# A change to a kernel

A Trainium2 kernel in raw Bass. Each change is traced through the code before it is run; then its result is given, and at the end why.

## The inputs

From the reference program:

~~~python
kernel_name = 'mk_vit_tower_d1_tok_img256_r4_616a53'
~~~

The reference program's inputs, by name, type and shape:

~~~text
x: float32 [32, 64, 64, 1]
L0_tok_p_w: float32 [32, 3]
L0_tok_p_b: float32 [32]
L0_tok_fw: float32 [4, 2, 32, 32, 12, 12, 2]
L0_tok_w1_w: float32 [4, 32, 32]
L0_tok_w1_b: float32 [4, 32]
L0_tok_w2_w: float32 [4, 32, 32]
L0_tok_w2_b: float32 [4, 32]
L0_tok_q1_w: float32 [4, 32]
L0_tok_q1_b: float32 [4]
L0_tok_q2_w: float32 [1, 4]
L0_tok_q2_b: float32 [1]
L0_attn_Wq: float32 [64, 512]
L0_attn_bq: float32 [512]
L0_attn_Wk: float32 [64, 512]
L0_attn_bk: float32 [512]
L0_attn_Wv: float32 [64, 512]
L0_attn_bv: float32 [512]
L0_attn_Wu: float32 [512, 64]
L0_attn_bu: float32 [64]
L0_ffn_Wq_pk: float32 [64, 512]
L0_ffn_pk_keys: float32 [2, 64, 8, 32]
L0_ffn_Wq: float32 [64, 512]
L0_ffn_keys_table: float32 [32768, 64]
L0_ffn_values_table: float32 [32768, 64]
L0_ffn_Wo: float32 [512, 64]
~~~

## The kernel

This version passes the check below. Parts that the changes do not touch are left out, as marked.

~~~python
from contextlib import ExitStack
import numpy as np
import concourse.bass as bass
from concourse import mybir
ALU = mybir.AluOpType
ACT = mybir.ActivationFunctionType
AX = mybir.AxisListType
F32 = mybir.dt.float32
U32 = mybir.dt.uint32
P = 128
B, S = 32, 64
C = 32
L = 4
M1 = 12
GB = 4
G = B // GB
HE = 8
K = 16
NK = 64
NKV = NK * NK
MID = 4
J = M1 * M1
XP = S // 2
BANK = 512
PAIRS = [(a, K // (a + 1)) for a in range(K)]
NC = sum(n for _, n in PAIRS)
RING = 4
PIECES = 2 * HE
FY, FX = 2 * 2 * M1, 3 * 2 * M1
PAD = 96
BIG = 1e30
LOWEST = -3e38
EPS = 1e-5
def shape_constants():
    one = np.zeros
    w = 2 * np.pi / S
    kx = np.concatenate([np.arange(M1), np.arange(S - M1, S)])
    y, ky = np.arange(S), np.arange(M1)
# ... lines 39 to 45 left out
    fx = one((S, 2, 3, 2 * M1))
# ... lines 47 to 76 left out
    iota = np.tile(np.arange(NC) * 1.0, (P, 1))
    parts = dict(fy=fyp, fx=fxp, iv=ivp, g=g.reshape(P, 2 * P), ident=np.eye(P), grid=grid.reshape(P, 3 * XP),
                 strict=strict, causal=causal, rows=rows, img=img, q2m=q2m, hoff=hoff, iota=iota)
    at, o = {}, 0
    for n, a in parts.items():
        at[n] = (o, a.shape[1])
        o += a.shape[1]
# ... lines 84 to 91 stand in the diff
ATT_DVE = ["k0", "k1", "k2", "k3", "shifted", "prob", "pT", "oT"]
def wait_apart(eng, sem, value, turns):
    eng.wait_ge(sem, value)
    if not isinstance(value, int):
        eng.sem_inc(turns, 1)
def reached(eng, sem, steps, name, turn, apart_from=None):
    value = turn * len(steps) + steps.index(name) + 1
    if apart_from is None:
        eng.wait_ge(sem, value)
    else:
        wait_apart(eng, sem, value, apart_from)
def strided(t, start, dims, rows=(0, P)):
    pitch = 1
    for n in t.shape[1:]:
# ... lines 106 to 112 stand in the diff
    def add(self, ins):
        ins.then_inc(self.sem, 1)
        self.n += 1
    def so_far(self, eng):
        eng.wait_ge(self.sem, self.turn * self.per + self.n)
    def so_far_apart(self, eng, turns):
        wait_apart(eng, self.sem, self.turn * self.per + self.n, turns)
    def close(self):
        assert self.n == self.per, (self.sem, self.n)
def build(nc, x, const, w2s, w1s, fw, b1, b2, w2q, q1t, q2c, q2b, wq, wk, wv, wu, bu, wpk, pk, wq2, wo, table, out):
    ctx = ExitStack()
    with ctx:
        def sb(name, n, dt=F32):
            return ctx.enter_context(nc.sbuf_tensor(name, [P, n], dt))
        def sem(name):
            return ctx.enter_context(nc.semaphore(name))
        cst = sb("cst", CONST.shape[1])
        def const_of(name, rows=(0, P)):
            o, n = CONST_AT[name]
            return cst[rows[0]:rows[1], o:o + n]
        ident = const_of("ident")
        w2_all, w1_all = sb("w2_all", L * C), sb("w1_all", L * P)
        w2_now, w1_now, q_now = sb("w2_now", C), sb("w1_now", P), sb("q_now", C)
# ... lines 136 to 142 stand in the diff
        img_in = sb("img_in", XP * GB)
        pixT = sb("pixT", XP * P)
        pix = sb("pix", XP * P)
        ux = sb("ux", M1 * P)
        uxT = sb("uxT", M1 * P)
        vk = sb("vk", 3 * 2 * J)
        modes = sb("modes", J * 16)
# ... lines 150 to 153 left out
        mid = sb("mid", 2 * BANK)
        hT = sb("hT", GB * S)
        h1, h2, h2p = sb("h1", 2 * S), sb("h2", 2 * S), sb("h2p", 2 * S)
# ... lines 157 to 168 stand in the diff
        cand2 = sb("cand2", HE * NC)
# ... lines 170 to 178 stand in the diff
        loaded, built, slots, gath = sem("loaded"), sem("built"), sem("slots_free"), [sem(f"gathered{i}") for i in range(RING)]
        memz = sem("zeroed")
        pe_turns, dve_turns, pool_turns = sem("pe_turns"), sem("dve_turns"), sem("pool_turns")
# ... lines 182 to 194 stand in the diff
        r_full, r_act, r_dve = sem("relu_full"), sem("relu_act"), sem("relu_dve")
        l1_full, l1_act, l1_dve = sem("last_full"), sem("last_act"), sem("last_dve")
        pe_step, act_step, dve_step = sem("pe_step"), sem("act_step"), sem("dve_step")
# ... lines 198 to 204 stand in the diff
            return (strided(ux, t * 32, [(2, 16), (P, M1), (1, 2)]),
# ... lines 206 to 212 stand in the diff
        def mixT_tile(k):
            r = (0, 4 * M1)
# ... lines 215 to 219 left out
        def pixT_tile(t):
            return (strided(pixT, (t // 2 * 8 + t % 2) * P, [(2 * P, 4), (1, P)]),
# ... lines 222 to 232 stand in the diff
                     (w1_all[:, :], w1s)]
            assert len(loads) == N_LOADS
# ... lines 235 to 250 left out
        def _(pe):
            def mm(out_, lhsT, rhs, start=True, stop=True, **kw):
                return nc.tensor.matmul(out_, lhsT, rhs, start=start, stop=stop, **kw)
            def turned(out_, in_, rows=P):
                return nc.tensor.transpose(out_, in_, ident[0:rows, 0:rows])
            def pix_tile(c, bank, sem_):
                for i in range(4):
                    xp = 4 * c + i
                    last = turned(ps[:, bank, i * P:(i + 1) * P], pixT[:, xp * P:(xp + 1) * P])
                last.then_inc(sem_, 1)
            def mid_layer(weights, last):
                for c in range(8):
                    q = c % 4
                    ins = mm(ps[32 * q:32 * q + 32, c // 4, :], weights, pix[:, c * BANK:(c + 1) * BANK],
                             start=False, stop=last, skip_group_check=True)
                return ins
            def layer(n):
                for xp in range(XP):
                    t, i = divmod(xp, 8)
                    ins = mm(ps[:, 2 + t, i * FY:i * FY + PAD], pixT[:, xp * P:(xp + 1) * P], const_of("fy"))
                    if i == 7:
# ... lines 272 to 306 stand in the diff
                            comp = (0, 2, 1, 0)[2 * ro + ri]
                            slot = 2 * half + ri
                            for b in range(GB):
                                r = slice(32 * b, 32 * b + 32)
# ... lines 311 to 319 stand in the diff
                        ins = mm(ps[32 * q:32 * q + 32, 6 + kx // 6, at:at + 16], fw_now[:, j * C:(j + 1) * C],
# ... lines 321 to 328 stand in the diff
                                 mixed[:, (kyi * GB + b) * 48:(kyi * GB + b + 1) * 48], w1_now[:, :])
                    ins.then_inc(e_full, 1)
# ... lines 331 to 348 left out
                for t in range(8):
# ... lines 350 to 353 left out
                        pe.wait_ge(r_dve, n * 4 + 1)
                    mm(ps[:, (6, 7, 2, 3, 4, 5, 6, 7)[t], :], cst[:, o + p * P:o + (p + 1) * P],
# ... lines 356 to 368 stand in the diff
                        pe.wait_ge(l1_act, g * 4 + 1)
# ... lines 370 to 373 left out
                mid_layer(q_all[:, L * C:(L + 1) * C], True).then_inc(pe_step, 1)
# ... lines 375 to 387 left out
            def attention(i, turn):
                at, steps = att[i], ATT_PE[i]
                X, W = ((xT, wq_s), (xT2p, wq2_s))[i]
                for t in range(4):
                    for h in (2 * t, 2 * t + 1):
# ... lines 393 to 411 stand in the diff
                    for b in range(GB):
                        for h2 in range(2):
                            h = 2 * hp + h2
                            c = h * GB * S + b * S
# ... lines 416 to 421 stand in the diff
                    if k % 4 == 3:
# ... lines 423 to 425 left out
                for hp in range(4):
                    for bp in range(2):
                        for h2 in range(2):
                            for b2 in range(2):
                                r = slice(S * b2, S * b2 + S)
# ... lines 431 to 437 stand in the diff
                reached(pe, at["act"], ATT_ACT[i], "oT", turn)
                reached(pe, at["dve"], ATT_DVE, "oT", turn)
# ... lines 440 to 466 stand in the diff
                   skip_group_check=True)
            for k, s in enumerate([0] + list(range(L + 1, 2 * L + 1))):
                ins = mm(ps[:, 2, 0:MID], w2q_s[0:C + 1, s * P:(s + 1) * P], q1_s[0:C + 1, :],
# ... lines 470 to 485 stand in the diff
                return nc.scalar.activation(out_, in_, func, **kw)
            def bank(b, n=BANK, rows=(0, P)):
# ... lines 488 to 514 stand in the diff
                    act.wait_ge(f_full, n * 3 + k + 1)
                    copy(*zx_tile(k)).then_inc(f_act, 1)
                for t in (1, 3):
                    act.wait_ge(t3_full, n * 4 + t + 1)
                    copy(zxT[:, t * BANK:(t + 1) * BANK], bank(2 + t)).then_inc(t3_act, 1)
# ... lines 520 to 527 stand in the diff
                    copy(pix[:, c * BANK:(c + 1) * BANK], bank((2, 3, 4, 5, 6, 7, 2, 3)[c])).then_inc(l1_act, 1)
                reached(act, pe_step, PE_STEPS, "mid", g)
                copy(mid[:, :], ps[:, 0:2, :].rearrange("p a b -> p (a b)"), ACT.Relu).then_inc(act_step, 1)
            def deviation(g, i):
                reached(act, dve_step, DVE_STEPS, f"var{i}", g)
                nc.scalar.activation(rs[:, 0:2], rs[:, 2:4], ACT.Sqrt).then_inc(act_step, 1)
                reached(act, pe_step, PE_STEPS, f"x{i}", g)
                copy((xT, xT2)[i - 1][0:S, :], bank(6, 256, (0, S))).then_inc(act_step, 1)
            def attention(i, turn):
                at = att[i]
                for t in range(4):
                    reached(act, at["pe"], ATT_PE[i], f"q{t}", turn)
                    copy(qT[:, t * BANK:(t + 1) * BANK], bank(2 + t, BANK, (0, S)), scale=float(S) ** -0.5).then_inc(at["act"], 1)
# ... lines 541 to 578 stand in the diff
            v = nc.vector
            def bank(b, n=BANK, rows=(0, P)):
                return ps[rows[0]:rows[1], b, 0:n]
            def relu(out_, in_):
                return v.tensor_scalar(out_, in_, 0.0, None, ALU.max)
            def piece(k, turn):
                slot = k % RING
                dve.wait_ge(gath[slot], (turn * (PIECES // RING) + k // RING + 1) * K * 16)
                rows = strided(ring, slot * K * P, [(P, K), (1, P)])
                v.tensor_tensor(rows, rows, strided(wts, k * K, [(1, K), (0, P)]), ALU.mult).then_inc(piece_seq, 1)
# ... lines 589 to 621 stand in the diff
                m = strided(mixT, 0, [(C, GB), (1, C)], (0, 1))
                v.tensor_tensor(m, m, strided(b1_all, l * C, [(0, GB), (1, C)], (0, 1)), ALU.add).then_inc(e_dve, 1)
# ... lines 624 to 627 left out
                for t in (0, 2):
                    dve.wait_ge(t3_full, n * 4 + t + 1)
                    v.tensor_copy(zxT[:, t * BANK:(t + 1) * BANK], bank(2 + t)).then_inc(t3_dve, 1)
# ... lines 631 to 637 stand in the diff
                dve.wait_ge(img_sem, 16 * (g + 1))
# ... lines 639 to 644 left out
            def normalise(h, i, g, seq):
# ... lines 646 to 667 left out
                ins.then_inc(dve_step, 1)
            def attention(i, turn):
# ... lines 670 to 676 stand in the diff
                seq.add(v.tensor_tensor(rows, strided(ps, 4 * BANK, [(S, 16), (1, S)]),
# ... lines 678 to 681 left out
                v.tensor_tensor(rows, rows, strided(red, 0, [(1, 16), (0, S)]), ALU.subtract).then_inc(at["dve"], 1)
# ... lines 683 to 690 left out
                v.tensor_tensor(rows, rows, strided(red, 32, [(1, 16), (0, S)]), ALU.mult).then_inc(at["dve"], 1)
                reached(dve, at["pe"], ATT_PE[i], "pT1", turn)
                v.tensor_copy(pT[:, BANK:2 * BANK], bank(7)).then_inc(at["dve"], 1)
                reached(dve, at["pe"], ATT_PE[i], "o", turn)
# ... lines 695 to 712 stand in the diff
                seq.add(ins)
# ... lines 714 to 739 left out
                for h in range(HE):
                    ins = v.match_replace(rest[h], top[:, h * K:h * K + 8], score[h], LOWEST)
# ... lines 742 to 747 stand in the diff
                seq.add(ins)
# ... lines 749 to 751 left out
                seq.add(ins)
# ... lines 753 to 792 stand in the diff
                reached(dve, pe_step, PE_STEPS, "image", g)
# ... lines 794 to 799 left out
                ins.then_inc(dve_step, 1)
                reached(dve, pe_step, PE_STEPS, "h1", g)
# ... lines 802 to 831 stand in the diff
                ins = v.memset(o[S:S + 1, :], 1.0)
# ... lines 833 to 839 stand in the diff
            v.tensor_scalar(q2blk[:, :], const_of("q2m"), q2_s[:, 0:1], None, ALU.mult)
            dve.wait_ge(qall_pe, 1)
            for s in range(L + 1):
# ... lines 843 to 857 stand in the diff
        @block.gpsimd
        def _(pool):
            with pool.Fori(0, G) as g:
                for k in range(PIECES):
                    if k % HE == 0:
                        pool.wait_ge(idx_ready, g * 2 + k // HE + 1)
# ... lines 864 to 880 left out
    w2s = z(C, L, C)
    w2s[0:3, 0], w2s[3, 0] = a["tok_p_w"].T, a["tok_p_b"]
    w2s[:, 1:] = a["tok_w2_w"][:L - 1].transpose(2, 0, 1)
    laid["w2s"] = _np.tile(w2s.reshape(C, L * C), (4, 1))
# ... lines 885 to 890 left out
    b2 = z(2, C, L, GB, 2, 2)
# ... lines 892 to 894 left out
    w2q = z(C + 1, 2 * L + 1, GB, C)
# ... lines 896 to 929 left out
~~~

## The check

Each version is built for the chip and then run in the instruction-level simulator with its race detector on. The run must end, and the outputs must be finite and agree with the reference within bounds. A version can fail by a data race, a semaphore race, a deadlock, NaN or inf, wrong values, a read of memory that it has not written, or a refusal by the build. The simulator fills memory that was never written with NaN and refuses most reads of bytes that still belong to an earlier tile.

## Change 1, to the kernel above

~~~diff
--- before.py
+++ after.py
@@ -84,8 +84,8 @@
     return at, np.ascontiguousarray(np.concatenate(list(parts.values()), 1), dtype=np.float32)
 CONST_AT, CONST = shape_constants()
 PE_STEPS = ["mid", "image", "h1", "x1", "x2", "qpk", "sims0", "sims1"]
-ACT_STEPS = ["mid", "sd1", "x1", "sd2", "x2", "qpk", "sims0", "exp0", "sims1", "exp1"]
-DVE_STEPS = ["image", "h1", "var1", "xn1", "h2", "var2", "xn2", "top0", "top1"]
+ACT_STEPS = ["mid", "sd1", "x1", "sd2", "x2", "qpk", "sims0", "sims1"]
+DVE_STEPS = ["image", "h1", "var1", "xn1", "h2", "var2", "xn2"]
 ATT_PE = [["q0", "q1", "q2", "q3", "k0", "k1", "k2", "k3", "v0", "v1", "scores", "pT0", "pT1", "o", "y"],
           ["q0", "q1", "q2", "q3", "k0", "k1", "k2", "k3", "scores", "pT0", "pT1", "o", "y"]]
 ATT_ACT = [["q0", "q1", "q2", "q3", "v0", "v1", "exp", "pT", "oT"], ["q0", "q1", "q2", "q3", "exp", "pT", "oT"]]
@@ -106,7 +106,8 @@
         pitch *= n
     return bass.AP(tensor=t, offset=start + rows[0] * pitch,
                    ap=[[pitch, rows[1] - rows[0]]] + [[a, b] for a, b in dims])
-DVE_SEQ = 64
+DVE_SEQ = 21
+RANK_SEQ = 54
 class Steps:
     def __init__(self, sem, per, turn):
         self.sem, self.per, self.turn, self.n = sem, per, turn, 0
@@ -136,7 +137,7 @@
         q_all = sb("q_all", (L + 1) * C)
         fw_now = sb("fw_now", J * C)
         b1_all, b2_all = sb("b1_all", L * C), sb("b2_all", L * 16)
-        w2q_s, q1_s, q2_s, q2b_s, q2blk = sb("w2q_s", (2 * L + 1) * P), sb("q1_s", MID), sb("q2_s", 1), sb("q2b_s", 1), sb("q2blk", 16)
+        q1_s, q2_s, q2b_s, q2blk = sb("q1_s", MID), sb("q2_s", 1), sb("q2b_s", 1), sb("q2blk", 16)
         wq_s, wk_s, wv_s, wpk_s, wq2_s = (sb(n, HE * S) for n in ("wq_s", "wk_s", "wv_s", "wpk_s", "wq2_s"))
         wu_s, wo_s, bu_s = sb("wu_s", 4 * S), sb("wo_s", 4 * S), sb("bu_s", S)
         pk_s = sb("pk_s", 4 * 4 * NK)
@@ -157,12 +158,12 @@
         zero = sb("zero", C)
         stat, mv, rs, xn = sb("stat", 12), sb("mv", 4), sb("rs", 10), sb("xn", 2 * S)
         xT, xT2, xT2p = sb("xT", GB * S), sb("xT2", GB * S), sb("xT2p", GB * S)
-        qT, kT = pixT[0:S, 0:HE * GB * S], pixT[0:S, HE * GB * S:2 * HE * GB * S]
-        vv = sb("vv", 2 * HE * S)
+        qT, kT = pix[0:S, 0:HE * GB * S], pix[0:S, HE * GB * S:2 * HE * GB * S]
+        vv = mid
         sc, pT, oT = zxT, ux, uxT
         red = sb("red", 48)
-        qpk = sb("qpk", 4 * GB * S)
-        sims, sims2, oneh = ux, uxT, pix
+        qpk = pix
+        sims, sims2, oneh = sb("sims", 4 * HE * NK), sb("sims2", 2 * HE * NK), sb("oneh", HE // 4 * K * NC)
         vi = sb("vi", 2 * 2 * HE * K)
         iu = sb("iu", 2 * HE * K, U32)
         cand = sb("cand", 2 * HE * NC)
@@ -170,9 +171,9 @@
         top, pos, posf = sb("top", HE * K), sb("pos", HE * K, U32), sb("posf", HE * K)
         found, den = sb("found", HE * K), sb("den", 2 * HE)
         idx = sb("idx", 2 * HE * K, U32)
-        idx1n = sb("idx1n", HE * K, U32)
-        wts, wts1n = sb("wts", 2 * HE * K), sb("wts1n", HE * K)
+        wts = sb("wts", 2 * HE * K)
         ring = sb("ring", RING * K * P)
+        w2q_s = ring
         kv = sb("kv", 2 * HE * P)
         res = sb("res", 2 * S)
         ps = ctx.enter_context(nc.psum_tensor("ps", [P, 8, BANK], F32))
@@ -182,13 +183,13 @@
         qall_pe = sem("qall_pe")
         img_sem, img_done = sem("image_in"), sem("image_ready")
         fw_sem, staged = sem("fw_in"), sem("layer_weights")
-        a_full, a_act, a_dve = sem("ux_full"), sem("ux_act"), sem("ux_dve")
-        t1_full, t1_act, t1_dve = sem("pix_full"), sem("pix_act"), sem("pix_dve")
-        t2_full, t2_act, t2_dve = sem("uxT_full"), sem("uxT_act"), sem("uxT_dve")
-        v_full, v_act, v_dve = sem("vk_full"), sem("vk_act"), sem("vk_dve")
+        a_full, a_act = sem("ux_full"), sem("ux_act")
+        t1_full, t1_act = sem("pix_full"), sem("pix_act")
+        t2_full, t2_act = sem("uxT_full"), sem("uxT_act")
+        v_full, v_act = sem("vk_full"), sem("vk_act")
         q_full = sem("mid_layer")
         c_full, c_done, c_seq = sem("modes_full"), sem("modes_done"), sem("modes_seq")
-        m_full, m_act, m_dve = sem("mixed_full"), sem("mixed_act"), sem("mixed_dve")
+        m_full, m_act = sem("mixed_full"), sem("mixed_act")
         e_full, e_act, e_dve, e_seq = sem("mixT_full"), sem("mixT_act"), sem("mixT_dve"), sem("mixT_seq")
         f_full, f_act, f_dve = sem("zx_full"), sem("zx_act"), sem("zx_dve")
         t3_full, t3_act, t3_dve = sem("zxT_full"), sem("zxT_act"), sem("zxT_dve")
@@ -198,7 +199,8 @@
         att = [dict(pe=sem(f"att{i}_pe"), act=sem(f"att{i}_act"), dve=sem(f"att{i}_dve")) for i in range(2)]
         piece_seq, idx_ready = sem("piece_seq"), sem("idx_ready")
         att_seq = [sem("att0_seq"), sem("att1_seq")]
-        dve_seq, end_seq = sem("dve_seq"), sem("end_seq")
+        dve_seq, rank_seq = sem("dve_seq"), sem("rank_seq")
+        top_ready, exp_done = sem("top_ready"), sem("exp_done")
         saved, out_ready, stored = sem("saved"), sem("out_ready"), sem("stored")
         N_LOADS = 18
         def ux_tile(t):
@@ -206,7 +208,7 @@
                     strided(ps, (2 + t) * BANK, [(2 * M1, 16), (2, M1), (1, 2)]))
         def vk_tile(t):
             return (strided(vk, t * 6, [(1, 6), (J, 6), (M1, M1)]),
-                    strided(ps, (5 + t) * BANK, [(FX, 6), (M1, 6), (1, M1)]))
+                    strided(ps, (2 + t) * BANK, [(FX, 6), (M1, 6), (1, M1)]))
         def mixed_tile(t):
             return (strided(mixed, t * 24, [(4, 6), (48, 12), (1, 4)]),
                     strided(ps, (6 + t) * BANK, [(48, 6), (4, 12), (1, 4)]))
@@ -222,11 +224,11 @@
                     strided(ps, (6, 7, 2, 3, 4, 5, 6, 7)[t] * BANK, [(P, 4), (1, P)]))
         def oT_tile(b2):
             return (strided(oT, b2 * S, [(P, 2), (2 * P, 4), (1, S)]),
-                    strided(ps, b2 * BANK, [(4 * S, 2), (S, 4), (1, S)]))
+                    strided(ps, (2 + b2) * BANK, [(4 * S, 2), (S, 4), (1, S)]))
         block = ctx.enter_context(nc.Block())
         @block.sync
         def _(sp):
-            loads = [(cst[:, :], const), (w2_all[:, :], w2s), (b2_all[0:2 * C, :], b2), (w2q_s[0:C + 1, :], w2q),
+            loads = [(cst[:, :], const), (w2_all[:, :], w2s), (b2_all[0:2 * C, :], b2), (w2q_s[0:C + 1, 0:(2 * L + 1) * P], w2q),
                      (q1_s[0:C + 1, :], q1t), (q2_s[:, :], q2c), (q2b_s[:, :], q2b), (b1_all[0:1, :], b1),
                      (wq_s[0:S + 1, :], wq), (wk_s[0:S + 1, :], wk), (wv_s[0:S + 1, :], wv), (wpk_s[0:S + 1, :], wpk),
                      (wq2_s[0:S + 1, :], wq2), (wu_s[:, :], wu), (wo_s[:, :], wo), (bu_s[:, :], bu), (pk_s[:, :], pk),
@@ -272,35 +274,31 @@
                         ins.then_inc(a_full, 1)
                 pix_tile(0, 6, t1_full)
                 pix_tile(1, 7, t1_full)
-                pe.wait_ge(a_act, n * 2 + 2)
-                pe.wait_ge(a_dve, n * 2 + 2)
-                pix_tile(2, 2, t1_full)
-                pix_tile(3, 3, t1_full)
-                pe.wait_ge(t1_act, n * 4 + 1)
+                pe.wait_ge(a_act, n * 4 + 4)
                 for ky in range(M1):
                     t, i = divmod(ky, 4)
-                    ins = turned(ps[:, 4 + t, i * P:(i + 1) * P], ux[:, ky * P:(ky + 1) * P])
+                    ins = turned(ps[:, 2 + t, i * P:(i + 1) * P], ux[:, ky * P:(ky + 1) * P])
                     if i == 3:
                         ins.then_inc(t2_full, 1)
-                pe.wait_ge(t1_dve, n * 4 + 2)
-                pe.wait_ge(t1_act, n * 4 + 2)
-                pix_tile(4, 7, t1_full)
-                pix_tile(5, 2, t1_full)
-                pix_tile(6, 3, t1_full)
-                pe.wait_ge(t2_act, n * 2 + 2)
-                pe.wait_ge(t2_dve, n + 1)
-                pix_tile(7, 4, t1_full)
+                pix_tile(2, 5, t1_full)
+                pe.wait_ge(t1_act, n * 8 + 1)
+                pix_tile(3, 6, t1_full)
+                pe.wait_ge(t2_act, n * 3 + 3)
                 for ky in range(M1):
                     t, i = divmod(ky, 6)
-                    ins = mm(ps[:, 5 + t, i * FX:i * FX + PAD], uxT[:, ky * P:(ky + 1) * P], const_of("fx"))
+                    ins = mm(ps[:, 2 + t, i * FX:i * FX + PAD], uxT[:, ky * P:(ky + 1) * P], const_of("fx"))
                     if i == 5:
                         ins.then_inc(v_full, 1)
+                pe.wait_ge(t1_act, n * 8 + 2)
+                pix_tile(4, 7, t1_full)
+                pix_tile(5, 4, t1_full)
+                pe.wait_ge(t1_act, n * 8 + 4)
+                pix_tile(6, 6, t1_full)
+                pe.wait_ge(t1_act, n * 8 + 5)
+                pix_tile(7, 7, t1_full)
                 pe.wait_ge(staged, n * 3 + 3)
-                pe.wait_ge(t1_act, n * 4 + 4)
-                pe.wait_ge(t1_dve, n * 4 + 4)
-                mid_layer(q_now[:, :], False).then_inc(q_full, 1)
-                pe.wait_ge(v_act, n + 1)
-                wait_apart(pe, v_dve, n + 1, pe_turns)
+                pe.wait_ge(v_act, n * 2 + 2)
+                wait_apart(pe, t1_act, n * 8 + 6, pe_turns)
                 for ro in range(2):
                     for half in range(2):
                         for ri in range(2):
@@ -311,9 +309,12 @@
                                 ins = mm(ps[32 * slot:32 * slot + 32, 2 + b, ro * J:(ro + 1) * J], w2_now[r, :],
                                          vk[r, (2 * comp + half) * J:(2 * comp + half + 1) * J], skip_group_check=True)
                 ins.then_inc(c_full, 1)
+                pe.wait_ge(t1_act, n * 8 + 8)
+                mid_layer(q_now[:, :], False).then_inc(q_full, 1)
                 pe.wait_ge(fw_sem, n * 16 + 16)
-                pe.wait_ge(c_done, n + 1)
                 for kx in range(M1):
+                    if kx % 6 == 0:
+                        pe.wait_ge(c_done, n * 2 + kx // 6 + 1)
                     for ky in range(M1):
                         j, q = kx * M1 + ky, ky % 4
                         at = ((kx % 6) * 3 + ky // 4) * 16
@@ -321,8 +322,7 @@
                                  modes[:, j * 16:(j + 1) * 16], skip_group_check=True)
                     if kx % 6 == 5:
                         ins.then_inc(m_full, 1)
-                pe.wait_ge(m_act, n + 1)
-                pe.wait_ge(m_dve, n + 1)
+                pe.wait_ge(m_act, n * 2 + 2)
                 for kyi in range(3):
                     for b in range(GB):
                         ins = mm(ps[0:4 * M1, 2 + kyi, b * P:(b + 1) * P],
@@ -356,13 +356,20 @@
                        zxT[:, xqq * BANK:(xqq + 1) * BANK]).then_inc(r_full, 1)
                 pe.wait_ge(r_act, n * 4 + 4)
                 pe.wait_ge(r_dve, n * 4 + 4)
-            def tokenizer(g):
+            def tokenizer(g, g_last):
                 pe.wait_ge(img_done, g + 1)
                 for c in range(8):
                     q = c % 4
                     mm(ps[32 * q:32 * q + 32, c // 4, 0:16], zero[:, 0:C], zero[:, 0:16], start=True, stop=False,
                        skip_group_check=True)
-                with pe.Fori(0, L) as l:
+                with pe.Fori(0, L // 2) as l:
+                    layer(g * L + l)
+                if g_last is not None:
+                    pe.wait_ge(slots, RING + (g_last + 1) * PIECES)
+                    pe.wait_ge(saved, g_last + 1)
+                    attention(1, g_last)
+                    wait_apart(pe, out_ready, g_last + 1, pe_turns)
+                with pe.Fori(L // 2, L) as l:
                     layer(g * L + l)
                 for c in range(8):
                     if c == 6:
@@ -393,19 +400,21 @@
                         ins = mm(ps[0:S, 2 + t, (h % 2) * 256:(h % 2 + 1) * 256], W[0:S + 1, h * S:(h + 1) * S], X[0:S + 1, :])
                     ins.then_inc(at["pe"], 1)
                 for t in range(4):
+                    if t >= 2:
+                        reached(pe, at["act"], ATT_ACT[i], f"q{t - 2}", turn, pe_turns)
                     for h in (2 * t, 2 * t + 1):
                         if i == 0:
-                            ins = mm(ps[0:S, (6, 7, 0, 1)[t], (h % 2) * 256:(h % 2 + 1) * 256],
+                            ins = mm(ps[0:S, (6, 7, 2, 3)[t], (h % 2) * 256:(h % 2 + 1) * 256],
                                      wk_s[0:S + 1, h * S:(h + 1) * S], X[0:S + 1, :])
                         else:
                             for tt in range(2):
-                                ins = turned(ps[0:S, (6, 7, 0, 1)[t], (h % 2) * 256 + tt * P:(h % 2) * 256 + (tt + 1) * P],
+                                ins = turned(ps[0:S, (6, 7, 2, 3)[t], (h % 2) * 256 + tt * P:(h % 2) * 256 + (tt + 1) * P],
                                              kv[:, (tt * HE + h) * P:(tt * HE + h) * P + S])
                     ins.then_inc(at["pe"], 1)
                 if i == 0:
                     for t in range(2):
-                        reached(pe, at["act"], ATT_ACT[i], f"q{t}", turn)
-                        mm(ps[:, 2 + t, :], X[0:S + 1, t * P:(t + 1) * P], wv_s[0:S + 1, :]).then_inc(at["pe"], 1)
+                        reached(pe, at["dve"], ATT_DVE, f"k{t}", turn)
+                        mm(ps[:, 6 + t, :], X[0:S + 1, t * P:(t + 1) * P], wv_s[0:S + 1, :]).then_inc(at["pe"], 1)
                 reached(pe, at["act"], ATT_ACT[i], "q3", turn)
                 reached(pe, at["dve"], ATT_DVE, "k3", turn, pe_turns)
                 for hp in range(4):
@@ -416,6 +425,8 @@
                             ins = mm(ps[S * h2:S * h2 + S, 4 + hp // 2, (hp % 2) * 256 + b * S:(hp % 2) * 256 + (b + 1) * S],
                                      qT[:, c:c + S], kT[:, c:c + S], skip_group_check=True)
                 ins.then_inc(at["pe"], 1)
+                if i == 0:
+                    reached(pe, at["act"], ATT_ACT[i], "v1", turn)
                 reached(pe, at["dve"], ATT_DVE, "prob", turn)
                 for k in range(8):
                     ins = turned(ps[:, 6 + k // 4, (k % 4) * P:(k % 4 + 1) * P], sc[:, k * P:(k + 1) * P])
@@ -431,7 +442,7 @@
                                 h = 2 * hp + h2
                                 v = vv[r, bp * 512 + h * S:bp * 512 + (h + 1) * S] if i == 0 else \
                                     kv[r, (bp * HE + h) * P + S:(bp * HE + h + 1) * P]
-                                ins = mm(ps[S * h2:S * h2 + S, b2, (bp * 4 + hp) * S:(bp * 4 + hp + 1) * S], v,
+                                ins = mm(ps[S * h2:S * h2 + S, 2 + b2, (bp * 4 + hp) * S:(bp * 4 + hp + 1) * S], v,
                                          pT[r, (hp * 2 + bp) * P + h2 * S:(hp * 2 + bp) * P + (h2 + 1) * S],
                                          skip_group_check=True)
                 ins.then_inc(at["pe"], 1)
@@ -440,27 +451,28 @@
                 W = (wu_s, wo_s)[i]
                 for bp in range(2):
                     for hp in range(4):
-                        ins = mm(ps[:, 2, bp * S:(bp + 1) * S], oT[:, (hp * 2 + bp) * P:(hp * 2 + bp + 1) * P],
+                        ins = mm(ps[:, 4, bp * S:(bp + 1) * S], oT[:, (hp * 2 + bp) * P:(hp * 2 + bp + 1) * P],
                                  W[:, hp * S:(hp + 1) * S], start=(hp == 0), stop=(hp == 3), skip_group_check=True)
                 ins.then_inc(at["pe"], 1)
             def key_scores(g):
                 reached(pe, act_step, ACT_STEPS, "x2", g)
                 for c in range(4):
-                    ins = mm(ps[:, 3 + c // 2, (c % 2) * 256:(c % 2 + 1) * 256], wpk_s[0:S + 1, c * P:(c + 1) * P], xT2[0:S + 1, :])
+                    ins = mm(ps[:, 2 + c // 2, (c % 2) * 256:(c % 2 + 1) * 256], wpk_s[0:S + 1, c * P:(c + 1) * P], xT2[0:S + 1, :])
                 ins.then_inc(pe_step, 1)
                 reached(pe, act_step, ACT_STEPS, "qpk", g)
                 for t in range(2):
                     for c in range(4):
-                        ins = mm(ps[:, (5, 6, 7, 0)[2 * t + c // 2], (c % 2) * 256:(c % 2 + 1) * 256],
+                        ins = mm(ps[:, 4 + 2 * t + c // 2, (c % 2) * 256:(c % 2 + 1) * 256],
                                  qpk[:, c * 256 + t * P:c * 256 + (t + 1) * P], pk_s[:, c * 256:(c + 1) * 256])
                     ins.then_inc(pe_step, 1)
-            def group(g):
-                tokenizer(g)
+            def group(g, g_last):
+                tokenizer(g, g_last)
                 features_down(g, "xn1")
                 reached(pe, act_step, ACT_STEPS, "x1", g)
                 attention(0, g)
                 features_down(g, "xn2")
                 key_scores(g)
+                reached(pe, act_step, ACT_STEPS, "sims1", g)
             pe.wait_ge(loaded, 16 * N_LOADS)
             for s in range(1, L + 1):
                 mm(ps[:, 2, s * MID:(s + 1) * MID], w2q_s[0:C + 1, s * P:(s + 1) * P], q1_s[0:C + 1, :],
@@ -470,16 +482,14 @@
                          start=(k == 0), stop=(k == L), skip_group_check=True)
             ins.then_inc(qall_pe, 1)
             pe.wait_ge(built, 1)
-            group(0)
-            with pe.Fori(1, G) as g:
-                group(g)
-                pe.wait_ge(slots, RING + g * PIECES)
-                pe.wait_ge(saved, g)
-                reached(pe, act_step, ACT_STEPS, "sims1", g)
-                attention(1, g - 1)
-            pe.wait_ge(slots, RING + G * PIECES)
-            pe.wait_ge(saved, G)
-            attention(1, G - 1)
+            group(0, None)
+            group(1, None)
+            with pe.Fori(2, G) as g:
+                group(g, g - 2)
+            for turn in (G - 2, G - 1):
+                pe.wait_ge(slots, RING + (turn + 1) * PIECES)
+                pe.wait_ge(saved, turn + 1)
+                attention(1, turn)
         @block.scalar
         def _(act):
             def copy(out_, in_, func=ACT.Copy, **kw):
@@ -488,27 +498,29 @@
                 return ps[rows[0]:rows[1], b, 0:n]
             def layer(g, l):
                 n = g * L + l
-                copy(w2_now[:, :], w2_all[:, bass.ds(l * C, C)]).then_inc(staged, 1)
-                copy(w1_now[:, :], w1_all[:, bass.ds(l * P, P)]).then_inc(staged, 1)
-                copy(q_now[:, :], q_all[:, bass.ds(l * C, C)]).then_inc(staged, 1)
-                for t in (0, 2):
+                copy(w2_now[:, :], w2_all[:, l * C:(l + 1) * C]).then_inc(staged, 1)
+                copy(w1_now[:, :], w1_all[:, l * P:(l + 1) * P]).then_inc(staged, 1)
+                copy(q_now[:, :], q_all[:, l * C:(l + 1) * C]).then_inc(staged, 1)
+                def pix_tile(c):
+                    act.wait_ge(t1_full, n * 8 + c + 1)
+                    copy(pix[:, c * BANK:(c + 1) * BANK], bank((6, 7, 5, 6, 7, 4, 6, 7)[c])).then_inc(t1_act, 1)
+                for t in range(4):
                     act.wait_ge(a_full, n * 4 + t + 1)
                     copy(*ux_tile(t)).then_inc(a_act, 1)
-                for c, b in ((0, 6), (2, 2)):
-                    act.wait_ge(t1_full, n * 8 + c + 1)
-                    copy(pix[:, c * BANK:(c + 1) * BANK], bank(b)).then_inc(t1_act, 1)
-                act.wait_ge(t2_full, n * 3 + 1)
-                copy(uxT[:, 0:BANK], bank(4)).then_inc(t2_act, 1)
-                act.wait_ge(t2_full, n * 3 + 3)
-                copy(uxT[:, 2 * BANK:3 * BANK], bank(6)).then_inc(t2_act, 1)
-                act.wait_ge(t1_full, n * 8 + 6)
-                copy(pix[:, 5 * BANK:6 * BANK], bank(2)).then_inc(t1_act, 1)
-                act.wait_ge(v_full, n * 2 + 1)
-                copy(*vk_tile(0)).then_inc(v_act, 1)
-                act.wait_ge(t1_full, n * 8 + 8)
-                copy(pix[:, 7 * BANK:8 * BANK], bank(4)).then_inc(t1_act, 1)
-                act.wait_ge(m_full, n * 2 + 1)
-                copy(*mixed_tile(0)).then_inc(m_act, 1)
+                pix_tile(0)
+                for t in range(3):
+                    act.wait_ge(t2_full, n * 3 + t + 1)
+                    copy(uxT[:, t * BANK:(t + 1) * BANK], bank(2 + t)).then_inc(t2_act, 1)
+                pix_tile(1)
+                pix_tile(2)
+                for t in range(2):
+                    act.wait_ge(v_full, n * 2 + t + 1)
+                    copy(*vk_tile(t)).then_inc(v_act, 1)
+                for c in range(3, 8):
+                    pix_tile(c)
+                for t in range(2):
+                    act.wait_ge(m_full, n * 2 + t + 1)
+                    copy(*mixed_tile(t)).then_inc(m_act, 1)
                 act.wait_ge(e_full, n * 3 + 2)
                 copy(*mixT_tile(1)).then_inc(e_act, 1)
                 for k in (0, 2):
@@ -520,8 +532,16 @@
                 for t in (0, 2, 4, 6):
                     act.wait_ge(r_full, n * 8 + t + 1)
                     copy(*pixT_tile(t), ACT.Relu).then_inc(r_act, 1)
-            def tokenizer(g):
-                with act.Fori(0, L) as l:
+            def weigh(turn, t):
+                act.wait_ge(top_ready, turn * 2 + t + 1)
+                nc.scalar.activation(top[:, :], top[:, :], ACT.Exp).then_inc(exp_done, 1)
+            def tokenizer(g, g_rank, g_last):
+                for l in range(L):
+                    if l % 2 and g_rank is not None:
+                        weigh(g_rank, l // 2)
+                    if l == L // 2 and g_last is not None:
+                        attention(1, g_last)
+                        store(g_last)
                     layer(g, l)
                 for c in (0, 2, 4, 6):
                     act.wait_ge(l1_full, g * 8 + c + 1)
@@ -541,38 +561,38 @@
                 if i == 0:
                     for t in range(2):
                         reached(act, at["pe"], ATT_PE[i], f"v{t}", turn)
-                        copy(vv[:, t * BANK:(t + 1) * BANK], bank(2 + t)).then_inc(at["act"], 1)
+                        copy(vv[:, t * BANK:(t + 1) * BANK], bank(6 + t)).then_inc(at["act"], 1)
                 reached(act, at["dve"], ATT_DVE, "shifted", turn)
                 nc.scalar.activation(sc[:, 0:1024], sc[:, 0:1024], ACT.Exp).then_inc(at["act"], 1)
                 reached(act, at["pe"], ATT_PE[i], "pT0", turn)
                 copy(pT[:, 0:BANK], bank(6)).then_inc(at["act"], 1)
                 reached(act, at["pe"], ATT_PE[i], "o", turn)
                 copy(*oT_tile(0)).then_inc(at["act"], 1)
-            def group(g):
-                tokenizer(g)
+            def group(g, g_rank, g_last):
+                tokenizer(g, g_rank, g_last)
                 deviation(g, 1)
                 attention(0, g)
                 deviation(g, 2)
                 reached(act, pe_step, PE_STEPS, "qpk", g)
-                copy(qpk[:, :], ps[:, 3:5, :].rearrange("p a b -> p (a b)")).then_inc(act_step, 1)
+                copy(qpk[:, 0:2 * BANK], ps[:, 2:4, :].rearrange("p a b -> p (a b)")).then_inc(act_step, 1)
                 for t in range(2):
                     reached(act, pe_step, PE_STEPS, f"sims{t}", g)
-                    copy(sims[:, 0:BANK], bank((5, 7)[t]))
-                    copy(sims[:, BANK:2 * BANK], bank((6, 0)[t])).then_inc(act_step, 1)
-                    reached(act, dve_step, DVE_STEPS, f"top{t}", g)
-                    nc.scalar.activation(top[:, :], top[:, :], ACT.Exp).then_inc(act_step, 1)
+                    copy(sims[:, t * 2 * BANK:(t + 1) * 2 * BANK],
+                         ps[:, 4 + 2 * t:6 + 2 * t, :].rearrange("p a b -> p (a b)")).then_inc(act_step, 1)
             def store(turn):
                 act.wait_ge(out_ready, turn + 1)
                 act.dma_start(out[bass.ds(turn, 1)].rearrange("a t p n -> p (a t) n"),
                               res[:, :].rearrange("p (t n) -> p t n", t=2)).then_inc(stored, 16)
             act.wait_ge(built, 1)
-            group(0)
-            with act.Fori(1, G) as g:
-                group(g)
-                attention(1, g - 1)
-                store(g - 1)
-            attention(1, G - 1)
-            store(G - 1)
+            group(0, None, None)
+            group(1, 0, None)
+            with act.Fori(2, G) as g:
+                group(g, g - 1, g - 2)
+            weigh(G - 1, 0)
+            weigh(G - 1, 1)
+            for turn in (G - 2, G - 1):
+                attention(1, turn)
+                store(turn)
             act.wait_ge(stored, 16 * G + 16)
         @block.vector
         def _(dve):
@@ -589,33 +609,21 @@
                 dve.wait_ge(piece_seq, turn * PIECES + k + 1)
                 v.tensor_reduce(kv[:, k * P:(k + 1) * P], strided(ring, slot * K * P, [(1, P), (P, K)]), AX.X,
                                 ALU.add).then_inc(slots, 1)
-            def layer(g, l, take):
+            def layer(g, l, work):
                 n = g * L + l
-                for t in (1, 3):
-                    dve.wait_ge(a_full, n * 4 + t + 1)
-                    v.tensor_copy(*ux_tile(t)).then_inc(a_dve, 1)
-                for c, b in ((1, 7), (3, 3)):
-                    dve.wait_ge(t1_full, n * 8 + c + 1)
-                    v.tensor_copy(pix[:, c * BANK:(c + 1) * BANK], bank(b)).then_inc(t1_dve, 1)
-                dve.wait_ge(t2_full, n * 3 + 2)
-                v.tensor_copy(uxT[:, BANK:2 * BANK], bank(5)).then_inc(t2_dve, 1)
-                for c, b in ((4, 7), (6, 3)):
-                    dve.wait_ge(t1_full, n * 8 + c + 1)
-                    v.tensor_copy(pix[:, c * BANK:(c + 1) * BANK], bank(b)).then_inc(t1_dve, 1)
-                dve.wait_ge(v_full, n * 2 + 2)
-                v.tensor_copy(*vk_tile(1)).then_inc(v_dve, 1)
-                take(0)
+                v.tensor_tensor(modes[0:2 * C, 0:16], modes[0:2 * C, 0:16], b2_all[0:2 * C, l * 16:(l + 1) * 16],
+                                ALU.add).then_inc(c_seq, 1)
+                work(0)
+                dve.wait_ge(c_seq, n + 1)
                 dve.wait_ge(c_full, n + 1)
-                for h in range(2):
-                    m = strided(modes, 2 * h, [(4, GB), (1, 2), (16, J)], (64 * h, 64 * h + 64))
-                    v.tensor_tensor(m, m, strided(ps, 2 * BANK, [(BANK, GB), (J, 2), (1, J)], (64 * h, 64 * h + 64)),
-                                    ALU.add).then_inc(c_seq, 1)
-                dve.wait_ge(c_seq, n * 2 + 2)
-                v.tensor_tensor(modes[0:2 * C, 0:16], modes[0:2 * C, 0:16], b2_all[0:2 * C, l * 16:(l + 1) * 16],
-                                ALU.add).then_inc(c_done, 1)
-                take(1)
-                dve.wait_ge(m_full, n * 2 + 2)
-                v.tensor_copy(*mixed_tile(1)).then_inc(m_dve, 1)
+                for part in range(2):
+                    for h in range(2):
+                        r = (64 * h, 64 * h + 64)
+                        m = strided(modes, part * J // 2 * 16 + 2 * h, [(4, GB), (1, 2), (16, J // 2)], r)
+                        ins = v.tensor_tensor(m, m, strided(ps, 2 * BANK + part * J // 2, [(BANK, GB), (J, 2), (1, J // 2)], r),
+                                              ALU.add)
+                    ins.then_inc(c_done, 1)
+                work(1)
                 dve.wait_ge(e_full, n * 3 + 1)
                 v.tensor_copy(*mixT_tile(0)).then_inc(e_seq, 1)
                 dve.wait_ge(e_seq, n + 1)
@@ -631,7 +639,6 @@
                 for t in (1, 3, 5, 7):
                     dve.wait_ge(r_full, n * 8 + t + 1)
                     relu(*pixT_tile(t)).then_inc(r_dve, 1)
-                take(2)
             def spread_images(g, seq):
                 seq.add(v.memset(pixT[:, :], 0.0))
                 seq.add(v.memset(modes[:, :], 0.0))
@@ -670,7 +677,7 @@
                 at, seq = att[i], Steps(att_seq[i], (5, 4)[i], turn)
                 for t in range(4):
                     reached(dve, at["pe"], ATT_PE[i], f"k{t}", turn)
-                    v.tensor_copy(kT[:, t * BANK:(t + 1) * BANK], bank((6, 7, 0, 1)[t], BANK, (0, S))).then_inc(at["dve"], 1)
+                    v.tensor_copy(kT[:, t * BANK:(t + 1) * BANK], bank((6, 7, 2, 3)[t], BANK, (0, S))).then_inc(at["dve"], 1)
                 reached(dve, at["pe"], ATT_PE[i], "scores", turn)
                 rows = strided(sc, 0, [(S, 16), (1, S)])
                 o = CONST_AT[("strict", "causal")[i]][0]
@@ -695,18 +702,20 @@
                 v.tensor_copy(*oT_tile(1)).then_inc(at["dve"], 1)
                 reached(dve, at["pe"], ATT_PE[i], "y", turn)
                 seq.close()
-            def rank(t, g, seq, take):
+            def rank(t, g, seq):
                 ranks = [strided(vi, (r // HE * 2 * HE + r % HE) * K, [(1, K)]) for r in range(2 * HE)]
+                sim = [sims[:, (t * 2 * HE + r) * NK:(t * 2 * HE + r + 1) * NK] for r in range(2 * HE)]
                 reached(dve, act_step, ACT_STEPS, f"sims{t}", g, dve_turns)
                 for r in range(2 * HE):
-                    ins = v.max(ranks[r][:, 0:8], sims[:, r * NK:(r + 1) * NK])
+                    ins = v.max(ranks[r][:, 0:8], sim[r])
                 seq.add(ins)
                 seq.so_far_apart(dve, dve_turns)
                 for r in range(2 * HE):
-                    ins = v.match_replace(sims2[:, r * NK:(r + 1) * NK], ranks[r][:, 0:8], sims[:, r * NK:(r + 1) * NK], LOWEST)
+                    ins = v.match_replace(sims2[:, r * NK:(r + 1) * NK], ranks[r][:, 0:8], sim[r], LOWEST)
                 seq.add(ins)
                 for r in range(2 * HE):
-                    v.max_index(iu[:, r * K:r * K + 8], ranks[r][:, 0:8], sims[:, r * NK:(r + 1) * NK])
+                    v.max_index(iu[:, r * K:r * K + 8], ranks[r][:, 0:8], sim[r])
+                yield
                 seq.so_far_apart(dve, dve_turns)
                 for r in range(2 * HE):
                     ins = v.max(ranks[r][:, 8:16], sims2[:, r * NK:(r + 1) * NK])
@@ -742,6 +751,7 @@
                 seq.add(ins)
                 for h in range(HE):
                     v.max_index(pos[:, h * K:h * K + 8], top[:, h * K:h * K + 8], score[h])
+                yield
                 seq.so_far_apart(dve, dve_turns)
                 for h in range(HE):
                     ins = v.max(top[:, h * K + 8:h * K + 16], rest[h])
@@ -753,40 +763,61 @@
                 seq.add(v.tensor_copy(den[:, 0:HE], strided(top, 0, [(K, HE)])))
                 seq.so_far(dve)
                 v.tensor_tensor(strided(top, 0, [(K, HE), (1, K)]), strided(top, 0, [(K, HE), (1, K)]),
-                                strided(den, 0, [(1, HE), (0, K)]), ALU.subtract).then_inc(dve_step, 1)
+                                strided(den, 0, [(1, HE), (0, K)]), ALU.subtract).then_inc(top_ready, 1)
                 seq.add(v.tensor_copy(posf[:, :], pos[:, :]))
-                seq.so_far(dve)
-                for hh in range(2):
-                    hot = oneh[:, 0:HE // 2 * K * NC]
+                for hh in range(4):
+                    yield
+                    seq.so_far(dve)
+                    hot = oneh[:, 0:HE // 4 * K * NC]
                     seq.add(v.tensor_tensor(hot.rearrange("p (m c) -> p m c", c=NC),
-                                            strided(posf, hh * HE // 2 * K, [(1, HE // 2 * K), (0, NC)]),
-                                            strided(cst, CONST_AT["iota"][0], [(0, HE // 2 * K), (1, NC)]), ALU.is_equal))
+                                            strided(posf, hh * HE // 4 * K, [(1, HE // 4 * K), (0, NC)]),
+                                            strided(cst, CONST_AT["iota"][0], [(0, HE // 4 * K), (1, NC)]), ALU.is_equal))
                     seq.so_far(dve)
-                    hot3 = strided(oneh, 0, [(K * NC, HE // 2), (NC, K), (1, NC)])
-                    seq.add(v.tensor_tensor(hot3, hot3, strided(cand, (HE + hh * HE // 2) * NC, [(NC, HE // 2), (0, K), (1, NC)]),
+                    hot3 = strided(oneh, 0, [(K * NC, HE // 4), (NC, K), (1, NC)])
+                    seq.add(v.tensor_tensor(hot3, hot3, strided(cand, (HE + hh * HE // 4) * NC, [(NC, HE // 4), (0, K), (1, NC)]),
                                             ALU.mult))
                     seq.so_far(dve)
-                    seq.add(v.tensor_reduce(found[:, hh * HE // 2 * K:(hh + 1) * HE // 2 * K],
+                    seq.add(v.tensor_reduce(found[:, hh * HE // 4 * K:(hh + 1) * HE // 4 * K],
                                             hot.rearrange("p (m c) -> p m c", c=NC), AX.X, ALU.add))
-                    seq.so_far(dve)
-                if t == 0:
-                    v.tensor_copy(idx[:, 0:HE * K], found[:, :]).then_inc(idx_ready, 1)
-                else:
-                    seq.add(v.tensor_copy(idx1n[:, :], found[:, :]))
-                reached(dve, act_step, ACT_STEPS, f"exp{t}", g)
+                seq.so_far(dve)
+                v.tensor_copy(idx[:, t * HE * K:(t + 1) * HE * K], found[:, :]).then_inc(idx_ready, 1)
+                yield
+                dve.wait_ge(exp_done, g * 2 + t + 1)
                 w = strided(top, 0, [(K, HE), (1, K)])
                 seq.add(v.tensor_reduce(den[:, 0:HE], w, AX.X, ALU.add))
                 seq.so_far(dve)
                 seq.add(v.reciprocal(den[:, HE:2 * HE], den[:, 0:HE]))
                 seq.so_far(dve)
-                seq.add(v.tensor_tensor((wts, wts1n)[t][:, 0:HE * K].rearrange("p (h k) -> p h k", k=K), w,
+                seq.add(v.tensor_tensor(wts[:, t * HE * K:(t + 1) * HE * K].rearrange("p (h k) -> p h k", k=K), w,
                                         strided(den, HE, [(1, HE), (0, K)]), ALU.mult))
                 seq.so_far(dve)
-            def group(g, take):
+            def group(g, g_rank, g_last):
                 seq = Steps(dve_seq, DVE_SEQ, g)
+                rseq = Steps(rank_seq, RANK_SEQ, g_rank)
+                ranking = [rank(t, g_rank, rseq) if g_rank is not None else None for t in range(2)]
+                def ranks(t, count):
+                    for _ in range(count):
+                        if ranking[t]:
+                            next(ranking[t], None)
+                def pieces(turn, ks):
+                    if turn is not None:
+                        for k in ks:
+                            piece(k, turn)
                 spread_images(g, seq)
+                plan = [(lambda: (ranks(0, 2), pieces(g_last, [11])), lambda: (ranks(0, 1), pieces(g_last, [12]))),
+                        (lambda: (ranks(0, 5), pieces(g_last, [13])), lambda: (ranks(0, 9), pieces(g_last, [14, 15]))),
+                        (lambda: (ranks(1, 2), pieces(g_rank, [0])), lambda: (ranks(1, 1), pieces(g_rank, [1, 2]))),
+                        (lambda: (ranks(1, 5), pieces(g_rank, [3])), lambda: (ranks(1, 9), pieces(g_rank, [4, 5])))]
                 for l in range(L):
-                    layer(g, l, lambda i: take(3 * l + i))
+                    if l == L // 2:
+                        if g_last is not None:
+                            finish(g_last)
+                            dve.wait_ge(out_ready, g_last + 1)
+                        if g_rank is not None:
+                            keep_tokens()
+                    layer(g, l, lambda i: plan[l][i]())
+                if g_rank is not None:
+                    rseq.close()
                 for c in (1, 3, 5, 7):
                     dve.wait_ge(l1_full, g * 8 + c + 1)
                     v.tensor_copy(pix[:, c * BANK:(c + 1) * BANK], bank((2, 3, 4, 5, 6, 7, 2, 3)[c])).then_inc(l1_dve, 1)
@@ -802,30 +833,23 @@
                 v.tensor_copy(h1[:, :], bank(5, 2 * S)).then_inc(dve_step, 1)
                 reached(dve, dve_step, DVE_STEPS, "h1", g)
                 normalise(h1, 1, g, seq)
-                take(12)
+                pieces(g_rank, [6, 7])
                 attention(0, g)
-                seq.add(v.tensor_tensor(h2[:, :], h1[:, :], bank(2, 2 * S), ALU.add))
+                seq.add(v.tensor_tensor(h2[:, :], h1[:, :], bank(4, 2 * S), ALU.add))
                 seq.so_far(dve)
                 h3 = h2[:, :].rearrange("p (t s) -> p t s", t=2)
                 v.tensor_tensor(h3, h3, strided(bu_s, 0, [(0, 2), (1, S)]), ALU.add).then_inc(dve_step, 1)
                 reached(dve, dve_step, DVE_STEPS, "h2", g)
                 normalise(h2, 2, g, seq)
-                take(13)
-                rank(0, g, seq, take)
-                take(14)
-                rank(1, g, seq, take)
-                take(15)
+                pieces(g_rank, [8, 9, 10])
                 seq.close()
-            def set_aside(g, first):
-                v.tensor_copy(idx[:, HE * K:2 * HE * K], idx1n[:, :]).then_inc(idx_ready, 1)
-                v.tensor_copy(wts[:, HE * K:2 * HE * K], wts1n[:, :])
             def keep_tokens():
                 v.tensor_copy(h2p[:, :], h2[:, :])
                 v.tensor_copy(xT2p[0:S + 1, :], xT2[0:S + 1, :]).then_inc(saved, 1)
             def finish(turn):
                 attention(1, turn)
                 dve.wait_ge(stored, 16 * turn + 16)
-                v.tensor_tensor(res[:, :], h2p[:, :], bank(2, 2 * S), ALU.add).then_inc(out_ready, 1)
+                v.tensor_tensor(res[:, :], h2p[:, :], bank(4, 2 * S), ALU.add).then_inc(out_ready, 1)
             for z in (zero, modes, zx, mixT, q_all):
                 v.memset(z[:, :], 0.0)
             for o in (xT, xT2):
@@ -833,7 +857,7 @@
             ins.then_inc(memz, 1)
             dve.wait_ge(memz, 1)
             v.memset(res[:, :], 0.0).then_inc(stored, 16)
-            v.memset(ring[:, 0:1], 0.0).then_inc(slots, RING)
+            v.memset(red[:, :], 0.0).then_inc(slots, RING)
             dve.wait_ge(loaded, 16 * N_LOADS)
             v.tensor_scalar(b1_all[0:1, :], b1_all[0:1, :], float(S), None, ALU.mult)
             v.tensor_scalar(b2_all[0:2 * C, :], b2_all[0:2 * C, :], float(S), None, ALU.mult)
@@ -843,15 +867,21 @@
                 ins = v.tensor_tensor(strided(q_all, s * C, [(MID, GB), (1, MID)]), strided(ps, 2 * BANK + s * MID, [(0, GB), (1, MID)]),
                                       const_of("img").rearrange("p (b m) -> p b m", m=MID), ALU.mult)
             ins.then_inc(built, 1)
-            group(0, lambda k: None)
-            set_aside(0, True)
+            group(0, None, None)
+            group(1, 0, None)
+            with dve.Fori(2, G) as g:
+                group(g, g - 1, g - 2)
+            rseq = Steps(rank_seq, RANK_SEQ, G - 1)
+            for _ in rank(0, G - 1, rseq):
+                pass
+            for k in range(11, PIECES):
+                piece(k, G - 2)
+            for _ in rank(1, G - 1, rseq):
+                pass
+            rseq.close()
+            finish(G - 2)
+            dve.wait_ge(out_ready, G - 1)
             keep_tokens()
-            with dve.Fori(1, G) as g:
-                group(g, lambda k: piece(k, g - 1))
-                set_aside(g, False)
-                finish(g - 1)
-                dve.wait_ge(out_ready, g)
-                keep_tokens()
             for k in range(PIECES):
                 piece(k, G - 1)
             finish(G - 1)
~~~

### Trace

**Step 1. Hunks in order.**
- ACT_STEPS loses exp0 and exp1. DVE_STEPS loses top0 and top1.
- DVE_SEQ goes from 64 to 21, and RANK_SEQ=54 is new.
- qT/kT/qpk alias `pix`, `vv` aliases `mid`, `w2q_s` aliases `ring`. `sims`, `sims2` and `oneh` get their own space. idx1n and wts1n go.
- The `_dve` semaphores of the ux, pix, uxT, vk and mixed stages go. rank_seq, top_ready and exp_done come.
- vk_tile moves to banks 2,3 and oT_tile to banks 2,3.
- PE layer: new bank order and waits, later mid_layer, split c_done. PE tokenizer: attention(1) between layers 1 and 2.
- PE attention: k in 6,7,2,3, v in 6,7, o in 2,3, y in 4. key_scores uses banks 2-7.
- ACT takes all front copies, and `weigh` holds the Exp of `top`.
- DVE: b2 added first, rank as a generator, pieces spread by `plan`, a new tail. The slots seed memset moves to `red`.

**Step 2. Space.** Removed: 4608+4096+4096+512+512 = 13824 bytes. Added: sims 8192, sims2 4096, oneh 2·16·50·4 = 6400, which is 18688. Net growth is 4864 bytes. The printed buffers come to roughly 190 KB. Several lines (zx, mixed, mixT, part of cst) are left out, so no exact total can be formed. Plausible sizes stay below about 208 KiB.

**Step 3. Step counts.** Does 21/54 fit? Each rank gains two more hh trips of three adds (+6), and rank 1 loses the idx1n add. If an old rank had r adds, 2(r+6)=54 gives r=21. The old total 64 = A+21+22 gives A=21. Both asserts hold together.

**Step 4. PE layer banks.** ux fills 2-5, pix0 fills 6 and pix1 fills 7.
- `pe.wait_ge(a_act, n * 4 + 4)` frees 2-5. uxT takes 2,3,4 and pix2 takes 5.
- pix3 into 6 follows t1_act 1. t2_act 3 frees 2-4, and vk takes 2,3.
- pix4 into 7 follows t1_act 2, and pix5 takes 4.
- pix6 into 6 follows t1_act 4. pix7 into 7 follows t1_act 5.

The ACT list `(6, 7, 5, 6, 7, 4, 6, 7)` agrees. The modes matmuls on 2-5 wait for v_act 2 and t1_act 6, covering bank 5 (pix2) and bank 4 (pix5). mid_layer waits for t1_act 8 and uses banks 0,1. Mixed on 6,7 follows that same wait.

**Step 5. Cycle in the layer?** ACT order is ux0-3, pix0, uxT0-2, pix1, pix2, vk0-1, pix3-7. PE needs t1_act 1 before pix3, which ACT gives early. vk needs t2_act 3, given before pix1. pix4 needs t1_act 2, given before vk, and t1_act 4 comes after vk, which PE has already issued. No cycle.

**Step 6. modes.** Does the early b2 add race? In layer n, PE's read of modes in layer n-1 precedes e_full, on which DVE already waited. In layer 0 the modes memset is the second `seq.add` in spread_images. The later so_far stands in lines left out; the pixT memset needs one before images are placed in pixT, so it is expected there. c_seq gives one per layer, matched by `dve.wait_ge(c_seq, n + 1)`. The accumulation splits at j=72, exactly kx=6, and `c_done` is 2 per layer. mixT on banks 2-4 comes after c_done 2 and m_act 2.

**Step 7. Attention banks.** k2/k3 write 2,3 after act q0/q1. v writes 6,7 after DVE k0/k1. pT transposes into 6,7 follow the new wait on v1. o writes 2,3 after k3 was read. y writes 4 after "prob". Banks 0,1, holding the running accumulator, are never touched when attention(1) sits inside the tokenizer.

**Step 8. Aliases in mid-tokenizer.** Between layers 1 and 2 only pixT, modes and banks 0,1 live on. pix, ux, uxT and zxT are rewritten by layer 2, and PE has finished reading them before q0. kT ends at column 4096 = 32·128. `wait_apart(pe, out_ready, g_last + 1, pe_turns)` protects bank 4 before ux of layer 2. vv in `mid` is written after PE used mid for the features, and qpk in pix after the scores.

**Step 9. ring as w2q_s.** The DMA writes 1152 of 8192 columns. PE reads them before qall_pe. The first gather needs idx_ready, which DVE raises in group 1 only after qall_pe. The old memset of ring[:,0:1] would collide with the load, but it is now on `red`.

**Step 10. Generator trips.** Yields are one after max_index, one after pos, four in hh and one after idx. Call 3 reaches top_ready, call 7 ends at idx_ready and call 8 finishes. Calls for t=0 are 2, 1, 5: finished in layer 1's work(0). It waits exp_done 2g+1, and ACT runs weigh before its layer 1, needing top_ready from DVE's layer 0. For t=1 it is layers 2 and 3, with weigh before layer 3. No cycle, and `top` is untouched by DVE between top_ready and exp_done.

**Step 11. Pieces, idx and wts.** Group g=2: pieces 11-15 of turn 0 in layers 0,1, then 0-5 of turn 1, later 6-10. wts[0:128] is rewritten in layer 1, when pieces 0-7 of turn 0 are past. The second half is rewritten in layer 3, after 15. idx follows the same pattern, since each gather was awaited through `gath`. kv[:,0:P] is rewritten after finish(g_last), so PE has read it. PE's `slots` target 4+16 is met in layer 1. Pool's own slot wait is left out.

**Step 12. Saved tokens and sims.** keep_tokens runs in groups 1 to 7 and once in the tail, 8 times. In group 2 PE needs saved 1, given in group 1. xT2 is safe to read, since rank had waited on sims0. h2 is overwritten only later in the group. ACT rewrites sims after DVE's var steps, past both ranks.

**Step 13. Tail.** DVE rank 0, pieces 11-15 of turn 6, rank 1, finish(6), keep_tokens (saved 8), 16 pieces, finish(7). ACT does weigh, weigh, then attention 6 and 7. PE attention 7 waits for saved 8, hence after bank 4 was read. stored for turn 7 needs 128 = 16+7·16.

**Step 14. Weighing.** No fault is found. The riskiest new access is attention(1) inside the tokenizer, which reuses banks 2-7 and pix. It is closed by the out_ready wait and by keeping off banks 0,1. Remaining doubt lies in unseen space and the unseen so_far. The forecast is that the version passes.

Verdict before the run: it passes the check (chance of passing: 82 in 100).

### Result

The version passed the check.

## Why change 1 passed

A near version failed with a data race:

~~~text
PsumBankConflict: PSUM bank conflict (core 0): PE WRITE(ps) and the earlier DVE READ(ps) both use PSUM bank 4, partitions 0-31, and nothing orders them: the earlier instruction is DVE instruction #772 and engine PE is only synchronized with DVE instructions through #771.
Prior Instruction I-5971 : DVE TensorTensor wait:S[stored]>=R[DVE_tmp_5871] out=[dt.float32@res_set:[[128, 128], [1, 128]]] in=[dt.float32@h2p_set:[[128, 128], [1, 128]], dt.float32@ps_set+2048:[[4096, 128], [1, 128]]] op=AluOpType.add  update:S[out_ready]++1
[cut]
~~~

From that version to this one:

~~~diff
--- before.py
+++ after.py
@@ -369,4 +369,5 @@
                     pe.wait_ge(saved, g_last + 1)
                     attention(1, g_last)
+                    wait_apart(pe, out_ready, g_last + 1, pe_turns)
                 with pe.Fori(L // 2, L) as l:
                     layer(g * L + l)
~~~

The change runs `attention(1, g_last)` between the tokenizer's layers 1 and 2 and moves its `y` result to bank 4. DVE's `finish` then reads that bank: `v.tensor_tensor(res[:, :], h2p[:, :], bank(4, 2 * S), ALU.add).then_inc(out_ready, 1)`. PE goes straight on to `with pe.Fori(L // 2, L) as l:`, whose first matmuls fill banks 2 to 5. The line between them, `wait_apart(pe, out_ready, g_last + 1, pe_turns)`, holds PE until that read has completed.

The near version lacks only this line. Its message names the DVE read, I-5971: ps+2048 is 4 × 512, so bank 4; it waits on `stored` and increments `out_ready`. PE was synchronized only through DVE #771, one instruction short of the read, #772. The PE instruction is not named; likely it is layer 2's matmul with `const_of("fy")` into `ps[:, 2 + t, ...]` at t=2.

The rule is on the Trainium skill's PSUM page: two engines on one bank and quadrant at once raise PSUM_COLLISION, so semaphores must guard the bank. The message applies it. In the tail, `saved` does the same work: attention 7 waits for saved 8, and `keep_tokens` follows the wait on `out_ready`. A run on the chip is not run.

The trace in hindsight. The forecast was right. Step 8 decided it, naming the `out_ready` wait as what "protects bank 4 before ux of layer 2"; step 13 closed the tail. Recounted: growth is 18688 − 13824 = 4864 bytes, the step counts are 21 and 54, there are seven yields and so eight calls (2 + 1 + 5), and keep_tokens runs eight times. Step 2's "roughly 190 KB" was a rough sum of the printed buffers, and its fit below 208 KiB was a guess about the unprinted ones; step 6 rested on an unseen so_far, step 8 on unseen mid readers, and step 11 on Pool's unseen slot wait. The pass settles the space doubt, and shows no fault from the others in the simulator only.

To carry over. When a block is moved between two stages that reuse its PSUM banks, find the last read of its result on the other engine and check that the next stage's first write waits for that read, not merely for the block's earlier steps.
